# A change to a kernel

A Trainium2 kernel in raw Bass. Each change is traced through the code before it is run; then its result is given, and at the end why.

## The inputs

From the reference program:

~~~python
kernel_name = 'mk_perceiver_d1_seqx_r2_53ed5f'
~~~

The reference program's inputs, by name, type and shape:

~~~text
x: float32 [8, 64, 512]
ctx_1024: float32 [8, 1601, 512]
L0_xattn_Wq: float32 [512, 512]
L0_xattn_bq: float32 [512]
L0_xattn_Wk: float32 [512, 512]
L0_xattn_bk: float32 [512]
L0_xattn_Wv: float32 [512, 512]
L0_xattn_bv: float32 [512]
L0_xattn_Wo: float32 [512, 512]
L0_xattn_bo: float32 [512]
L0_attn_Wl: float32 [512, 512]
L0_attn_Wr: float32 [512, 512]
L0_attn_att_l: float32 [1, 64]
L0_attn_att_r: float32 [1, 64]
L0_attn_Wf: float32 [512, 512]
L0_attn_ln_gamma: float32 [512]
L0_attn_ln_beta: float32 [512]
L0_ffn_router_w: float32 [8, 512]
L0_ffn_router_b: float32 [8]
L0_ffn_w1: float32 [8, 4096, 512]
L0_ffn_b1: float32 [8, 4096]
L0_ffn_w2: float32 [8, 512, 2048]
L0_ffn_b2: float32 [8, 512]
~~~

## The kernel

This version passes the check below. Parts that the changes do not touch are left out, as marked.

~~~python
import concourse.bass as bass
from concourse import mybir
from contextlib import ExitStack
F32 = mybir.dt.float32
I32 = mybir.dt.int32
U32 = mybir.dt.uint32
ALU = mybir.AluOpType
ACT = mybir.ActivationFunctionType
AX = mybir.AxisListType
P = 128
B, S, D = 8, 64, 512
KEYS = 1601
TOK = B * S
T = TOK // P
KD = D // P
JF = KEYS // P
REST = KEYS - JF * P
J = JF + 1
H, HD = 8, 64
E, FF = 8, 2048
M2 = FF // P
W = 64
CH_MAX = 2 * TOK // W + E
PAIRS = B // 2
NC = (KEYS + 511) // 512
NCOLS = [min(512, KEYS - n * 512) for n in range(NC)]
PIECES = 4
SCALE = 1.0 / float(D / 16) ** 0.5
EPS = 1e-5
LOWEST = -3.0e38
class Order:
    def __init__(self, eng, sem, base=0):
        self.eng, self.sem, self.base, self.n = eng, sem, base, 0
    def step(self, ins):
        self.n += 1
        ins.then_inc(self.sem, 1)
        return self.n
    def settle(self, n=None):
        self.eng.wait_ge(self.sem, self.base + (self.n if n is None else n))
    def link(self, ins):
        self.step(ins)
        self.settle()
def perceiver_layer(nc, x, ctx_in, ctxT_in_, wq, bq, wk, bk, wv, bv, wo, bo, wl, wr, att_l, att_r, wf, gamma, beta,
                    rw, rb, w1, b1, w2, b2, out):
    es = ExitStack()
    def sem(name):
        return es.enter_context(nc.semaphore(name))
# ... lines 48 to 54 stand in the diff
        base_i = es.enter_context(nc.sbuf_tensor("base_i", [P, E + 1], I32))
        dest_i = es.enter_context(nc.sbuf_tensor("dest_i", [P, 2, T], I32))
        rows_in = nc.dram_tensor("rows_in", [(CH_MAX + 2) * W, D], F32, kind="Internal").ap()
        rows_out = nc.dram_tensor("rows_out", [(CH_MAX + 2) * W, D], F32, kind="Internal").ap()
        def area(start, *shape):
# ... lines 60 to 66 stand in the diff
            names = "abcd"[:len(shape)]
            return v.rearrange(f"p ({' '.join(names)}) -> p {' '.join(names)}",
                               **dict(zip(names[1:], shape[1:])))
        W1A, W2A, W1B = 0, NW1, NW1 + NW2
        w1buf = [area(W1A, PIECES, 2, KD, 512), area(W1B, PIECES, 2, KD, 512)]
        w2buf = area(W2A, M2, D)
        NT = 2 * KD * KEYS
# ... lines 74 to 141 stand in the diff
        cnt, chs, basef = take(E), take(E), take(E + 1)
        cmp7, cmp9 = take(E, 7), take(E + 1, E)
        endC = at
        at = shared
        b1_s = [take(PIECES, 512) for _ in range(2)]
        cols = take(D)
        b2_s = [cols[0:W, :], take(D)[0:W, :]]
        yrow = cols[W:P, :]
        xg = take(D)[0:W, :]
        xgT = take(KD, W)
        glu = [xn[:, 2, :], take(512)]
# ... lines 153 to 189 stand in the diff
        zero_ok, filled = sem("zero_ok"), sem("filled")
        scattered = sem("scattered")
        w1_in = [[sem(f"w1_in{i}_{n}") for n in range(PIECES)] for i in range(2)]
        w2_in = [sem(f"w2_in{n}") for n in range(2)]
        bias_in = [sem(f"bias_in{i}") for i in range(2)]
# ... lines 195 to 200 left out
        passed = {e.engine: sem(f"passed_{n}") for n, e in (("pe", nc.tensor), ("pool", nc.gpsimd), ("dve", nc.vector))}
        block = es.enter_context(nc.Block())
        def hold(eng, sem_, value):
            eng.wait_ge(sem_, value)
            eng.sem_inc(passed[eng.engine], 1)
        def chunk_range(eng, e):
            lo = eng.value_load(base_i[0:1, bass.ds(e, 1)], min_val=0, max_val=CH_MAX - 1)
            hi = eng.value_load(base_i[0:1, bass.ds(e + 1, 1)], min_val=1, max_val=CH_MAX)
            return lo, hi
# ... lines 210 to 216 stand in the diff
                o_ = n * 2 * KD * 512
                w_ = 2 * KD * NCOLS[n]
                sp.dma_start(ctxT[n].rearrange("p a k c -> p (a k c)"),
                             ctxT_in_[bass.ds(i, 1), :, o_:o_ + w_].rearrange("o p c -> (o p) c")).then_inc(ctxT_in[n], 16)
            def load_rows(i):
                for a_ in range(2):
                    rows = ctx_in[bass.ds(i * 2 + a_, 1), :, :].rearrange("o k d -> (o k) d")
                    sp.dma_start(ctx[a_][:, 0:JF, :],
                                 rows[0:JF * P, :].rearrange("(p j) d -> p j d", j=JF)).then_inc(ctx_in_s, 16)
# ... lines 226 to 234 stand in the diff
                    sp.wait_ge(sc_done, i * NC + (n + 1 - NC))
                    load_turned(i, n)
                sp.wait_ge(av_done, i)
                load_rows(i)
            def load_biases(e, r):
                for a_ in range(2):
                    sp.dma_start(b1_s[r][a_ * W:(a_ + 1) * W, :, :].rearrange("p q c -> p (q c)"),
                                 b1[bass.ds(e, 1), a_, :].rearrange("o c -> (o c)").partition_broadcast(W)).then_inc(bias_in[r], 16)
                sp.dma_start(b2_s[r], b2[bass.ds(e, 1), :].rearrange("o c -> (o c)").partition_broadcast(W)).then_inc(bias_in[r], 16)
# ... lines 244 to 248 left out
            def load_down(e):
                for n in range(2):
                    sp.dma_start(w2buf[:, n * (M2 // 2):(n + 1) * (M2 // 2), :].rearrange("p m d -> p (m d)"),
                                 w2[bass.ds(e, 1), :, n * (NW2 // 2):(n + 1) * (NW2 // 2)].rearrange("o p c -> (o p) c"))\
                      .then_inc(w2_in[n], 16)
            sp.wait_ge(av_done, PAIRS)
# ... lines 255 to 266 stand in the diff
                    _, hi = chunk_range(sp, ep * 2 + r)
                    sp.wait_ge(down_done, hi)
                    load_down(ep * 2 + (r + 1))
                    sp.wait_ge(yrow_ok, hi)
                    load_biases(ep * 2 + (r + 2), r)
                    load_weights(ep * 2 + (r + 2), r)
            _, hi = chunk_range(sp, E - 2)
            sp.wait_ge(down_done, hi)
# ... lines 275 to 280 left out
        def _(pool):
# ... lines 282 to 301 left out
            o.link(g.affine_select(out=place, in_=place, compare_op=ALU.not_equal, fill=1.0, base=-S,
                                   pattern=[[-1, S]], channel_multiplier=1))
            for i in range(2):
# ... lines 305 to 344 stand in the diff
            for k in range(2):
                for t in range(T):
                    pool.indirect_dma_start(
                        out=rows_in, out_offset=bass.IndirectOffsetOnAxis(ap=dest_i[:, k, t:t + 1].bitcast(U32), axis=0),
                        in_=xn[:, t, :], in_offset=None).then_inc(scattered, 16)
            pool.wait_ge(gate_ok, 1)
            pool.wait_ge(scattered, 16 * 2 * T)
# ... lines 352 to 363 left out
            for t in range(T):
                for k in range(2):
                    pool.indirect_dma_start(
                        out=got[:, k, t, :], out_offset=None, in_=rows_out,
                        in_offset=bass.IndirectOffsetOnAxis(ap=dest_i[:, k, t:t + 1].bitcast(U32), axis=0)).then_inc(got_in[t], 16)
        @block.scalar
        def _(act):
            a = nc.scalar
            for dst, src in ((bq_s, bq), (bk_s, bk), (bv_s, bv)):
                act.dma_start(dst, src).then_inc(small_in, 16)
            act.dma_start(rw_s, rw).then_inc(small_in, 16)
            act.dma_start(bo_s, bo.partition_broadcast(P)).then_inc(wide_in, 16)
# ... lines 376 to 381 stand in the diff
                             ACT.Copy).then_inc(xnT_ok, 1)
            act.wait_ge(small_in, 16 * 7)
            for m in range(KD):
                act.wait_ge(q_done, m + 1)
                a.activation(qT[:, m, :], bank[(0, 1, 6, 7)[m]][:, :], ACT.Identity,
                             bias=bq_s[:, m:m + 1]).then_inc(qT_ok, 1)
            for m in range(KD):
                act.wait_ge(qk_done, m + 1)
# ... lines 390 to 433 stand in the diff
                for u in range(2):
                    act.wait_ge(lin_ok, c * 2 + (u + 1))
                    a.activation(glu[u], glu[u], ACT.Silu).then_inc(silu_ok, 1)
                    act.wait_ge(hidt_done, c * 2 + (u + 1))
                    a.activation(hidT[:, u, :, :], bank[5 + u][:, :].rearrange("p (c n) -> p c n", c=4),
                                 ACT.Copy).then_inc(hidT_ok, 1)
        @block.tensor
        def _(pe):
            mm = nc.tensor.matmul
            def tr(dst, src, n=P):
                return nc.tensor.transpose(dst, src, ident[0:n, 0:n])
            def blocks(dst, lhs, rhs):
                for k in range(KD):
                    ins = mm(dst, lhs(k), rhs(k), start=(k == 0), stop=(k == KD - 1))
                return ins
            pe.wait_ge(const_ok, 1)
            for t in range(T):
                pe.wait_ge(xn_ok, t + 1)
                for k in range(KD):
                    ins = tr(bank[2 + t][:, k * P:(k + 1) * P], xn[:, t, k * P:(k + 1) * P])
# ... lines 454 to 462 left out
                    .then_inc(qk_done, 1)
            for t in range(T):
                ins = blocks(bank[0][:, t:t + 1], lambda k: qT[:, k, t * P:(t + 1) * P], lambda k: bk_s[:, k:k + 1])
# ... lines 466 to 558 stand in the diff
                mm(bank[5][:, t * E:(t + 1) * E], below, both[:, t, :], start=True, stop=(t == 0))
                for u in range(t):
                    mm(bank[5][:, t * E:(t + 1) * E], ones, both[:, u, :], start=False, stop=(u == t - 1))
            for t in range(T):
                ins = mm(bank[5][:, T * E:(T + 1) * E], ones, both[:, t, :], start=(t == 0), stop=(t == T - 1))
            ins.then_inc(rank_done, 1)
            def turn_rows(n):
                hold(pe, xg_in, n)
                for k in range(KD):
                    ins = tr(bank[7][:, k * W:(k + 1) * W], xg[:, k * P:(k + 1) * P], W)
                ins.then_inc(xgt_done, 1)
            def up(r, q):
                for k in range(KD):
                    for a_ in range(2):
                        ins = mm(bank[q][a_ * W:(a_ + 1) * W, :], xgT[:, k, :], w1buf[r][:, q, a_, k, :],
# ... lines 574 to 607 left out
                            down(1, n)
        @block.vector
# ... lines 610 to 711 stand in the diff
            o.link(v.tensor_tensor(lg, bank[4][:, 0:T * E].rearrange("p (t e) -> p t e", t=T), wideT(rb_s), ALU.add))
            def pick(src, best, hot):
# ... lines 714 to 775 left out
def kernel(**inputs):
# ... lines 777 to 785 left out
    b1 = a["L0_ffn_b1"].reshape(E, 2, 2, 2, 512)
# ... lines 787 to 810 left out
    ins, args = {}, []
    for name, arr in arrays.items():
        arr = np.ascontiguousarray(arr)
        ins[f"in_{name}"] = arr
        args.append(nc.dram_tensor(f"in_{name}", arr.shape, mybir.dt.from_np(arr.dtype), kind="ExternalInput").ap())
    args.append(nc.dram_tensor("out", (TOK, D), F32, kind="ExternalOutput").ap())
# ... lines 817 to 819 left out
~~~

## The check

Each version is built for the chip and then run in the instruction-level simulator with its race detector on. The run must end, and the outputs must be finite and agree with the reference within bounds. A version can fail by a data race, a semaphore race, a deadlock, NaN or inf, wrong values, a read of memory that it has not written, or a refusal by the build. The simulator fills memory that was never written with NaN and refuses most reads of bytes that still belong to an earlier tile.

## Change 1, to the kernel above

~~~diff
--- before.py
+++ after.py
@@ -48,7 +48,7 @@
     with es:
         NW1 = M2 * 2 * KD * P
         NW2 = M2 * D
-        NARENA = 53100
+        NARENA = 53184
         arena = es.enter_context(nc.sbuf_tensor("arena", [P, NARENA], F32))
         psum = es.enter_context(nc.psum_tensor("psum", [P, 8 * 512], F32))
         bank = [psum[:, i * 512:(i + 1) * 512] for i in range(8)]
@@ -60,7 +60,7 @@
             n = 1
             for s in shape:
                 n *= s
-            assert start + n <= NARENA
+            assert start + n <= NARENA, start + n
             v = arena[:, start:start + n]
             if len(shape) == 1:
                 return v
@@ -74,68 +74,54 @@
         NCTX = J * D
         ctxT = [area(n * 2 * KD * 512, 2, KD, NCOLS[n]) for n in range(NC)]
         ctx = [area(NT + i * NCTX, J, D) for i in range(2)]
-        at = NT
-        wq_s = area(at, KD, D)
-        wk_s = area(at + KD * D, KD, D)
-        xnT = area(at + 2 * KD * D, KD, TOK)
-        qT = area(at + 3 * KD * D, KD, TOK)
-        NB = KD * D
-        att_tmp = area(W1B, 4, 512)
-        assert NT + 2 * NCTX <= W1B + 2048
-        at = W1B + 2048
-        wv_s, wo_s, wl_s, wr_s, wf_s = (area(at + i * NB, KD, D) for i in range(5))
-        aT = area(at + 5 * NB, KD, TOK)
-        qkT = area(at + 6 * NB, KD, TOK)
-        vT = qkT
-        hT = aT
-        fr = wv_s.rearrange("p k d -> p (k d)").rearrange("p (t d) -> p t d", t=T)
-        hsT = vT
-        xT = hT
-        assert 7 * NB + 2048 <= NW1
-        at = W1B + NW1
+        at = NT + 2 * NCTX
         def take(*shape):
             nonlocal at
-            v = area(at, *shape)
             n = 1
-            for s in shape:
-                n *= s
+            for d_ in shape:
+                n *= d_
             at += n
-            return v
+            return area(at - n, *shape)
+        wv_s, wo_s, wl_s, wr_s, wf_s = (take(KD, D) for _ in range(5))
+        wq_s, wk_s, xnT, qT = wl_s, wr_s, wf_s, wo_s
+        qkT = take(KD, TOK)
+        x2T = qkT
+        pr = take(KEYS)
+        bo_s = pr[:, 0:D]
+        ao = take(D)
+        place = take(S)
+        same = take(P)
+        zeros = take(P)
+        assert at <= W1B + NW1, at
+        at = W1B + NW1
         xres = take(T, D)
         xn = take(T, D)
-        h_nat = xn
         ident = take(P)
-        ones = take(P)
-        same = take(P)
-        below = take(P)
-        place = take(S)
-        bq_s, bk_s, bv_s = take(KD), take(KD), take(KD)
-        iota = take(E)
-        over = take(7)
-        tri = take(E + 1, E)
-        rb_s = take(E)
-        rw_s = take(KD, E)
-        attl_s, attr_s = take(HD), take(HD)
-        stats, mv, rstd = take(T, 6), take(T, 2), take(T)
-        half = take(1)
         gate = take(2, T)
         shared = at
-        pr = take(KEYS)
-        prT = take(J, P)
+        gamma_s, beta_s = take(D), take(D)
         qp = take(KD, P)
-        ao = take(D)
+        v_nat, vT, h_nat, hT, fr, att_p = take(D), take(KD, P), take(D), take(KD, P), take(D), take(D)
+        wide = [take(D) for _ in range(2)]
+        yn, hsT = fr, vT
+        aT = hT
+        ones = take(P)
+        below = take(P)
+        bq_s, bk_s, bv_s = take(KD), take(KD), take(KD)
+        iota, over, tri = take(E), take(7), take(E + 1, E)
+        rb_s, rw_s = take(E), take(KD, E)
+        attl_s, attr_s = take(HD), take(HD)
+        stats, mv, rstd, half = take(T, 6), take(T, 2), take(T), take(1)
         bkq = take(T)
         bkq1, mx, mxr, nb, den, rec = (take(1) for _ in range(6))
-        bo_s = take(D)
-        zeros = take(D)
+        sl, sr, slm, srx = take(H), take(H), take(H), take(2)
+        lg = take(T, E)
+        over_prT = at
+        prT = take(J, P)
         endB = at
-        at = shared
-        lk = [take(D) for _ in range(2)]
-        spread = [take(2, H, S) for _ in range(1)][0]
-        gamma_s, beta_s = take(D), take(D)
-        sl, sr, slm, srx = take(T, H), take(T, H), take(T, H), take(2)
-        mxl = take(P)
-        lg, eq, cand, oh1, oh2, lg2, both, rank = (take(T, E) for _ in range(8))
+        at = over_prT
+        mxl = wide[0][:, 0:P]
+        eq, cand, oh1, oh2, lg2, both, rank = (take(T, E) for _ in range(7))
         top = take(2, T)
         idx, ew, wsum = take(T), take(T), take(T)
         dst_f = take(2, T)
@@ -153,37 +139,36 @@
         hid = [xn[:, 3, :], take(512)]
         hidT = xn[:, 0:2, :].rearrange("p u (c n) -> p u c n", c=4)
         endD = at
-        print("SBUF floats", endB, endC, endD)
         assert max(endB, endC, endD) <= NARENA, (endB, endC, endD)
         got = area(W1A, 2, T, D)
-        x_in = sem("x_in")
+        x_in = [sem(f"x_in{t}") for t in range(T)]
         wqk_in = sem("wqk_in")
         small_in = sem("small_in")
-        wide_in = sem("wide_in")
+        wide_in, gb_in = sem("bo_in"), sem("gamma_beta_in")
         ctxT_in = [sem(f"ctxT_in{n}") for n in range(NC)]
         ctx_in_s = sem("ctx_in")
         wc_in = sem("wc_in")
         const_ok = sem("const_ok")
         p_order, v_order, a_order = sem("p_order"), sem("v_order"), sem("a_order")
-        rstd_ok = sem("rstd_ok")
-        var_ok = sem("var_ok")
-        xn_ok = sem("xn_ok")
-        xb_ok = sem("xb_ok")
+        var_ok = [sem(f"var{n}_ok") for n in range(4)]
+        rstd_ok = [sem(f"rstd{n}_ok") for n in range(4)]
+        xn_ok, xb_ok = sem("xn_ok"), sem("xb_ok")
         xt_done, xnT_ok = sem("xt_done"), sem("xnT_ok")
         q_done, qT_ok = sem("q_done"), sem("qT_ok")
         qk_done, qkT_ok = sem("qk_done"), sem("qkT_ok")
         bkq_done, bkq_ok = sem("bkq_done"), sem("bkq_ok")
         qp_ok, sc_done, row_order, nb_ok, exp_ok = sem("qp_ok"), sem("sc_done"), sem("row_order"), sem("nb_ok"), sem("exp_ok")
-        prt_done, prt_act, prt_dve = sem("prt_done"), sem("prt_act"), sem("prt_dve")
+        prt_done, prT_ok = sem("prt_done"), sem("prT_ok")
         av_done, rec_ok, ao_ok, at_done, aT_ok = sem("av_done"), sem("rec_ok"), sem("ao_ok"), sem("at_done"), sem("aT_ok")
-        v_done, vT_ok = sem("v_done"), sem("vT_ok")
+        v_done, v_ok, vt_done, vT_ok = sem("v_done"), sem("v_ok"), sem("vt_done"), sem("vT_ok")
         o_done, x1_ok = sem("o_done"), sem("x1_ok")
         h_ok, ht_done, hT_ok = sem("h_ok"), sem("ht_done"), sem("hT_ok")
-        f_done, fr_ok = sem("f_done"), sem("fr_ok")
-        srs_ok, srT_done, mxl_ok, srm_done = sem("srs_ok"), sem("srT_done"), sem("mxl_ok"), sem("srm_done")
+        fl_done, fr_done, fr_ok = sem("fl_done"), sem("fr_done"), sem("fr_ok")
+        side_order, sr_ok, srT_done, mxl_ok, srm_done = sem("side_order"), sem("sr_ok"), sem("srT_done"), sem("mxl_ok"), sem("srm_done")
         spread_ok, st_done, arg_ok, pexp_ok = sem("spread_ok"), sem("st_done"), sem("arg_ok"), sem("pexp_ok")
         pden_done, pn_ok, hs_done, hsT_ok = sem("pden_done"), sem("pn_ok"), sem("hs_done"), sem("hsT_ok")
-        wf_done, yn_ok, x2_ok = sem("wf_done"), sem("yn_ok"), sem("x2_ok")
+        wf_done, yn_ok, g_order, x2_ok = sem("wf_done"), sem("yn_ok"), sem("g_order"), sem("x2_ok")
+        n_order, y_free = sem("n_order"), sem("y_free")
         xn2_ok, x2t_done, xT_ok = sem("xn2_ok"), sem("x2t_done"), sem("xT_ok")
         lg_done, top_ok, ew_ok, hot_ok, rank_done = sem("lg_done"), sem("top_ok"), sem("ew_ok"), sem("hot_ok"), sem("rank_done")
         base_ok, dest_ok, gate_ok = sem("base_ok"), sem("dest_ok"), sem("gate_ok")
@@ -210,7 +195,7 @@
         @block.sync
         def _(sp):
             for t in range(T):
-                sp.dma_start(xres[:, t, :], x[t * P:(t + 1) * P, :]).then_inc(x_in, 16)
+                sp.dma_start(xres[:, t, :], x[t * P:(t + 1) * P, :]).then_inc(x_in[t], 16)
             sp.dma_start(wq_s, wq).then_inc(wqk_in, 16)
             sp.dma_start(wk_s, wk).then_inc(wqk_in, 16)
             def load_turned(i, n):
@@ -226,9 +211,10 @@
                     sp.dma_start(ctx[a_][0:REST, JF, :], rows[JF * P:KEYS, :]).then_inc(ctx_in_s, 16)
             for n in range(NC):
                 load_turned(0, n)
+            load_rows(0)
+            sp.dma_start(wv_s, wv).then_inc(wc_in, 16)
             sp.wait_ge(bkq_done, 1)
-            load_rows(0)
-            for src, dst in ((wv, wv_s), (wo, wo_s), (wl, wl_s), (wr, wr_s), (wf, wf_s)):
+            for src, dst in ((wo, wo_s), (wl, wl_s), (wr, wr_s), (wf, wf_s)):
                 sp.dma_start(dst, src).then_inc(wc_in, 16)
             with sp.Fori(1, PAIRS) as i:
                 for n in range(NC):
@@ -255,12 +241,7 @@
             load_weights(0, 0)
             load_down(0)
             sp.wait_ge(lg_done, T)
-            sp.wait_ge(pn_ok, T)
             load_weights(1, 1)
-            sp.wait_ge(gate_ok, 1)
-            sp.wait_ge(scattered, 16 * 2 * T)
-            load_biases(0, 0)
-            load_biases(1, 1)
             sp.wait_ge(base_ok, 1)
             with sp.Fori(0, E // 2 - 1) as ep:
                 for r in range(2):
@@ -305,40 +286,47 @@
                 o.link(g.memset(same[i * S:(i + 1) * S, i * S:(i + 1) * S], 1.0))
             for e in range(1, E + 1):
                 o.link(g.memset(tri[:, e, 0:e], 1.0))
-            o.settle()
             g.memset(zeros, 0.0).then_inc(const_ok, 1)
-            pool.wait_ge(const_ok, 1)
-            for n in range((CH_MAX + 2) * W // P):
-                pool.dma_start(rows_in[n * P:(n + 1) * P, :], zeros).then_inc(filled, 16)
-                pool.dma_start(rows_out[n * P:(n + 1) * P, :], zeros).then_inc(filled, 16)
-            def layer_rstd(n):
-                pool.wait_ge(var_ok, n + 1)
-                g.tensor_tensor(rstd[:, n % T:n % T + 1], mv[:, n % T, 1:2], half, ALU.pow).then_inc(rstd_ok, 1)
+            def layer_rstd(kind, n, col):
+                pool.wait_ge(var_ok[kind], n + 1)
+                g.tensor_tensor(rstd[:, col:col + 1], mv[:, col, 1:2], half, ALU.pow).then_inc(rstd_ok[kind], 1)
             for n in range(T):
-                layer_rstd(n)
+                layer_rstd(0, n, n)
             pool.wait_ge(wide_in, 16)
             for t in range(T):
                 pool.wait_ge(xn_ok, t + 1)
                 g.tensor_tensor(xres[:, t, :], xres[:, t, :], bo_s, ALU.add).then_inc(xb_ok, 1)
             def queries(i):
                 g.tensor_copy(qp, qkT[:, :, bass.ds(i * P, P)]).then_inc(qp_ok, 1)
+            def tile_rows(ap, t):
+                return ap[:, bass.ds(t, 1), :].rearrange("p o d -> p (o d)")
+            def tile_c(t, more):
+                layer_rstd(1, t, 1)
+                if more:
+                    pool.wait_ge(sc_done, t * NC + 2 * NC)
+                    queries(t + 2)
+                layer_rstd(2, t, 2)
+                og = Order(pool, g_order, t * 2)
+                pool.wait_ge(yn_ok, t + 1)
+                og.link(g.tensor_tensor(yn, yn, gamma_s, ALU.mult))
+                og.link(g.tensor_tensor(yn, yn, beta_s, ALU.add))
+                rows = tile_rows(xres, t)
+                g.tensor_tensor(rows, rows, yn, ALU.add).then_inc(x2_ok, 1)
+                layer_rstd(3, t, 3)
             pool.wait_ge(qkT_ok, KD)
             queries(0)
-            with pool.Fori(1, PAIRS) as i:
-                pool.wait_ge(sc_done, i * NC)
-                queries(i)
-            for n in range(T, 3 * T):
-                layer_rstd(n)
-            for t in range(T):
-                pool.wait_ge(yn_ok, t + 1)
-                if t == 0:
-                    pool.wait_ge(wide_in, 48)
-                buf = xn[:, t, :]
-                o.link(g.tensor_tensor(buf, buf, gamma_s, ALU.mult))
-                o.link(g.tensor_tensor(buf, buf, beta_s, ALU.add))
-                g.tensor_tensor(xres[:, t, :], xres[:, t, :], buf, ALU.add).then_inc(x2_ok, 1)
-            for n in range(3 * T, 4 * T):
-                layer_rstd(n)
+            pool.wait_ge(sc_done, NC)
+            queries(1)
+            pool.wait_ge(gb_in, 32)
+            with pool.Fori(0, PAIRS - 2) as t:
+                tile_c(t, True)
+            tile_c(PAIRS - 2, False)
+            pool.wait_ge(const_ok, 1)
+            wide_zeros = zeros.unsqueeze(1).to_broadcast([P, KD, P])
+            for n in range((CH_MAX + 2) * W // P):
+                for table in (rows_in, rows_out):
+                    pool.dma_start(table[n * P:(n + 1) * P, :].rearrange("p (k c) -> p k c", k=KD), wide_zeros).then_inc(filled, 16)
+            tile_c(PAIRS - 1, False)
             pool.wait_ge(filled, 32 * ((CH_MAX + 2) * W // P))
             pool.wait_ge(dest_ok, 1)
             pool.wait_ge(xn2_ok, T)
@@ -376,6 +364,8 @@
             act.dma_start(rb_s, rb.partition_broadcast(P)).then_inc(small_in, 16)
             act.dma_start(attl_s, att_l.partition_broadcast(P)).then_inc(small_in, 16)
             act.dma_start(attr_s, att_r.partition_broadcast(P)).then_inc(small_in, 16)
+            act.dma_start(gamma_s, gamma.partition_broadcast(P)).then_inc(gb_in, 16)
+            act.dma_start(beta_s, beta.partition_broadcast(P)).then_inc(gb_in, 16)
             for t in range(T):
                 act.wait_ge(xt_done, t + 1)
                 a.activation(xnT[:, :, t * P:(t + 1) * P], bank[2 + t][:, :].rearrange("p (k c) -> p k c", k=KD),
@@ -390,44 +380,62 @@
                 a.activation(qkT[:, m, :], bank[2 + m][:, :], ACT.Copy).then_inc(qkT_ok, 1)
             act.wait_ge(bkq_done, 1)
             a.activation(bkq, bank[0][:, 0:T], ACT.Copy).then_inc(bkq_ok, 1)
-            with act.Fori(0, PAIRS) as i:
+            def wide_exp(i):
                 act.wait_ge(nb_ok, i + 1)
                 a.activation(pr, psum[:, 0:KEYS], ACT.Exp, bias=nb, scale=SCALE, accum_out=den).then_inc(exp_ok, 1)
-                for n in (0, 2):
+            def turned_exps(i):
+                for n in range(NC):
                     act.wait_ge(prt_done, i * NC + (n + 1))
-                    a.activation(prT[:, 4 * n:4 * n + 4, :], bank[4][:, :].rearrange("p (j c) -> p j c", j=4),
-                                 ACT.Copy).then_inc(prt_act, 1)
-                act.wait_ge(at_done, i + 1)
-                a.activation(aT[:, :, bass.ds(i * P, P)], bank[7][:, :].rearrange("p (k c) -> p k c", k=KD),
-                             ACT.Copy).then_inc(aT_ok, 1)
-            act.wait_ge(aT_ok, PAIRS)
-            act.dma_start(gamma_s, gamma.partition_broadcast(P)).then_inc(wide_in, 16)
-            act.dma_start(beta_s, beta.partition_broadcast(P)).then_inc(wide_in, 16)
-            for m in range(KD):
-                act.wait_ge(v_done, m + 1)
-                a.activation(vT[:, m, :], bank[m][:, :], ACT.Identity, bias=bv_s[:, m:m + 1]).then_inc(vT_ok, 1)
-            for t in range(T):
-                act.wait_ge(ht_done, t + 1)
-                a.activation(hT[:, :, t * P:(t + 1) * P], bank[t][:, :].rearrange("p (k c) -> p k c", k=KD),
-                             ACT.Copy).then_inc(hT_ok, 1)
-            for t in range(T):
-                act.wait_ge(f_done, 2 * t + 2)
-                a.activation(fr[:, t, :], bank[t][:, :], ACT.Copy).then_inc(fr_ok, 1)
-            for t in range(T):
+                    if n < NC - 1:
+                        ins = a.activation(prT[:, 4 * n:4 * n + 4, :], bank[n].rearrange("p (j c) -> p j c", j=4), ACT.Copy)
+                    else:
+                        ins = a.activation(prT[0:REST, JF, :], bank[n][0:REST, 0:P], ACT.Copy)
+                    ins.then_inc(prT_ok, 1)
+            def turned(dst, src, done, n, ok):
+                act.wait_ge(done, n)
+                a.activation(dst, src.rearrange("p (k c) -> p k c", k=KD), ACT.Copy).then_inc(ok, 1)
+            def values(t):
+                act.wait_ge(v_done, t + 1)
+                a.activation(v_nat, bank[5], ACT.Copy).then_inc(v_ok, 1)
+                act.wait_ge(vt_done, t + 1)
+                for k in range(KD):
+                    ins = a.activation(vT[:, k, :], bank[6][:, k * P:(k + 1) * P], ACT.Identity, bias=bv_s[:, k:k + 1])
+                ins.then_inc(vT_ok, 1)
+                turned(hT, bank[5], ht_done, t + 1, hT_ok)
+            def right_side(t):
+                act.wait_ge(fr_done, t + 1)
+                a.activation(fr, bank[7], ACT.Copy).then_inc(fr_ok, 1)
+            def heads(t):
                 act.wait_ge(arg_ok, t + 1)
-                a.activation(att_tmp[:, t, :], att_tmp[:, t, :], ACT.Exp).then_inc(pexp_ok, 1)
-            for t in range(T):
-                for b2_ in range(2):
-                    act.wait_ge(hs_done, 2 * t + b2_ + 1)
-                    a.activation(hsT[:, :, t * P + b2_ * S:t * P + (b2_ + 1) * S],
-                                 bank[4 + 2 * (t % 2) + b2_][:, 0:KD * S].rearrange("p (k c) -> p k c", k=KD),
-                                 ACT.Copy).then_inc(hsT_ok, 1)
-            for t in range(T):
-                act.wait_ge(x2t_done, t + 1)
-                a.activation(xT[:, :, t * P:(t + 1) * P], bank[t][:, :].rearrange("p (k c) -> p k c", k=KD),
-                             ACT.Copy).then_inc(xT_ok, 1)
+                a.activation(att_p, att_p, ACT.Exp).then_inc(pexp_ok, 1)
+                act.wait_ge(hs_done, t + 1)
+                for b_ in range(2):
+                    ins = a.activation(hsT[:, :, b_ * S:(b_ + 1) * S], bank[6 + b_][:, 0:KD * S].rearrange("p (k c) -> p k c", k=KD), ACT.Copy)
+                ins.then_inc(hsT_ok, 1)
+            wide_exp(0)
+            turned_exps(0)
+            turned(aT, bank[7], at_done, 1, aT_ok)
+            with act.Fori(1, PAIRS) as i:
+                values(i - 1)
+                wide_exp(i)
+                right_side(i - 1)
+                turned_exps(i)
+                heads(i - 1)
+                turned(aT, bank[7], at_done, i + 1, aT_ok)
+            values(PAIRS - 1)
+            right_side(PAIRS - 1)
+            heads(PAIRS - 1)
+            for t in range(T):
+                turned(x2T[:, :, t * P:(t + 1) * P], bank[(0, 1, 2, 3)[t]], x2t_done, t + 1, xT_ok)
             act.wait_ge(top_ok, 1)
             a.activation(ew, ew, ACT.Exp).then_inc(ew_ok, 1)
+            act.wait_ge(gate_ok, 1)
+            act.wait_ge(scattered, 16 * 2 * T)
+            for e in range(2):
+                for a_ in range(2):
+                    act.dma_start(b1_s[e][a_ * W:(a_ + 1) * W, :, :].rearrange("p q c -> p (q c)"),
+                                  b1[e, a_, :].partition_broadcast(W)).then_inc(bias_in[e], 16)
+                act.dma_start(b2_s[e], b2[e, :].partition_broadcast(W)).then_inc(bias_in[e], 16)
             act.wait_ge(base_ok, 1)
             total = act.value_load(base_i[0:1, E:E + 1], min_val=1, max_val=CH_MAX)
             with act.Fori(0, total) as c:
@@ -466,93 +474,110 @@
             ins.then_inc(bkq_done, 1)
             pe.wait_ge(qkT_ok, KD)
             pe.wait_ge(bkq_ok, 1)
-            with pe.Fori(0, PAIRS) as i:
-                hold(pe, qp_ok, i + 1)
-                for n in range(NC):
-                    hold(pe, ctxT_in[n], i * 16 + 16)
-                    for k in range(KD):
-                        for a_ in range(2):
-                            ins = mm(psum[a_ * S:(a_ + 1) * S, n * 512:n * 512 + NCOLS[n]], qp[:, k, a_ * S:(a_ + 1) * S],
-                                     ctxT[n][:, a_, k, :], start=(k == 0), stop=(k == KD - 1))
-                    ins.then_inc(sc_done, 1)
+            def scores(i, n):
+                hold(pe, ctxT_in[n], i * 16 + 16)
+                for k in range(KD):
+                    for a_ in range(2):
+                        ins = mm(psum[a_ * S:(a_ + 1) * S, n * 512:n * 512 + NCOLS[n]], qp[:, k, a_ * S:(a_ + 1) * S],
+                                 ctxT[n][:, a_, k, :], start=(k == 0), stop=(k == KD - 1))
+                ins.then_inc(sc_done, 1)
+            def turn_exps(i):
                 hold(pe, exp_ok, i + 1)
                 for n in range(NC):
-                    if n >= 2:
-                        hold(pe, (prt_act, prt_dve)[n % 2], i * 2 + 1)
                     for j in range(4 * n, min(4 * n + 4, J)):
                         w_ = REST if j == JF else P
-                        ins = tr(bank[4 + n % 2][0:w_, (j % 4) * P:(j % 4 + 1) * P], pr[:, j * P:j * P + w_])
+                        ins = tr(bank[n][0:w_, (j % 4) * P:(j % 4 + 1) * P], pr[:, j * P:j * P + w_])
                     ins.then_inc(prt_done, 1)
-                hold(pe, ctx_in_s, i * 64 + 64)
-                for j in range(J):
+            def weigh(i, js):
+                for j in js:
+                    if j == 0:
+                        hold(pe, ctx_in_s, i * 64 + 64)
                     if j % 4 == 0:
-                        n = j // 4
-                        hold(pe, (prt_act, prt_dve)[n % 2], i * 2 + (n // 2 + 1))
+                        hold(pe, prT_ok, i * NC + (j // 4 + 1))
                     w_ = REST if j == JF else P
                     for a_ in range(2):
-                        ins = mm(bank[6][a_ * S:(a_ + 1) * S, :], prT[0:w_, j, a_ * S:(a_ + 1) * S], ctx[a_][0:w_, j, :],
+                        ins = mm(bank[4][a_ * S:(a_ + 1) * S, :], prT[0:w_, j, a_ * S:(a_ + 1) * S], ctx[a_][0:w_, j, :],
                                  start=(j == 0), stop=(j == J - 1))
-                ins.then_inc(av_done, 1)
-                hold(pe, ao_ok, i + 1)
+                    if j == J - 1:
+                        ins.then_inc(av_done, 1)
+            def turn(dst, src, ok, n, done):
+                hold(pe, ok, n)
                 for k in range(KD):
-                    ins = tr(bank[7][:, k * P:(k + 1) * P], ao[:, k * P:(k + 1) * P])
-                ins.then_inc(at_done, 1)
-            pe.wait_ge(aT_ok, PAIRS)
+                    ins = tr(dst[:, k * P:(k + 1) * P], src[:, k * P:(k + 1) * P])
+                ins.then_inc(done, 1)
+            def project(dst, lhsT, w_, ok, n, done):
+                hold(pe, ok, n)
+                blocks(dst, lambda k: lhsT[:, k, :], lambda k: w_[:, k, :]).then_inc(done, 1)
+            def step_bc(i, b, c):
+                t = i - 1
+                if b:
+                    hold(pe, qp_ok, i + 1)
+                    scores(i, 0)
+                if c:
+                    hold(pe, y_free, t + 1)
+                    project(bank[5], aT, wv_s, aT_ok, t + 1, v_done)
+                if b:
+                    scores(i, 1)
+                if c:
+                    turn(bank[6], v_nat, v_ok, t + 1, vt_done)
+                if b:
+                    scores(i, 2)
+                if c:
+                    project(bank[7], vT, wo_s, vT_ok, t + 1, o_done)
+                if b:
+                    scores(i, 3)
+                if c:
+                    turn(bank[5], h_nat, h_ok, t + 1, ht_done)
+                    project(bank[6], hT, wl_s, hT_ok, t + 1, fl_done)
+                    blocks(bank[7], lambda k: hT[:, k, :], lambda k: wr_s[:, k, :]).then_inc(fr_done, 1)
+                if b:
+                    turn_exps(i)
+                if c:
+                    hold(pe, sr_ok, t + 1)
+                    tr(bank[5][0:H, 0:P], sr).then_inc(srT_done, 1)
+                if b:
+                    weigh(i, range(0, 2))
+                if c:
+                    hold(pe, mxl_ok, t + 1)
+                    mm(bank[5][:, 256:256 + H], mxl[0:H, :], ident[0:H, 0:H], start=True, stop=True).then_inc(srm_done, 1)
+                if b:
+                    weigh(i, range(2, 5))
+                if c:
+                    hold(pe, spread_ok, t + 1)
+                    for n in range(2):
+                        ins = mm(bank[6 + n], same, wide[n], start=True, stop=True)
+                    ins.then_inc(st_done, 1)
+                if b:
+                    weigh(i, range(5, 8))
+                if c:
+                    hold(pe, pexp_ok, t + 1)
+                    mm(bank[5], same, att_p, start=True, stop=True).then_inc(pden_done, 1)
+                if b:
+                    weigh(i, range(8, 10))
+                if c:
+                    hold(pe, pn_ok, t + 1)
+                    for h in range(H):
+                        for b_ in range(2):
+                            q = (h % 2) * HD
+                            ins = mm(bank[6 + b_][q:q + HD, (h // 2) * S:(h // 2 + 1) * S],
+                                     fr[b_ * S:(b_ + 1) * S, h * HD:(h + 1) * HD],
+                                     att_p[b_ * S:(b_ + 1) * S, h * S:(h + 1) * S], start=True, stop=True)
+                    ins.then_inc(hs_done, 1)
+                if b:
+                    weigh(i, range(10, J))
+                if c:
+                    project(bank[5], hsT, wf_s, hsT_ok, t + 1, wf_done)
+                if b:
+                    turn(bank[7], ao, ao_ok, i + 1, at_done)
+            step_bc(0, True, False)
             pe.wait_ge(wc_in, 16 * 5)
-            for m in range(KD):
-                blocks(bank[m][:, :], lambda k: wv_s[:, k, m * P:(m + 1) * P], lambda k: aT[:, k, :]).then_inc(v_done, 1)
-            pe.wait_ge(vT_ok, KD)
-            for t in range(T):
-                blocks(bank[4 + t][:, :], lambda k: vT[:, k, t * P:(t + 1) * P], lambda k: wo_s[:, k, :]).then_inc(o_done, 1)
-            for t in range(T):
-                pe.wait_ge(h_ok, t + 1)
-                for k in range(KD):
-                    ins = tr(bank[t][:, k * P:(k + 1) * P], h_nat[:, t, k * P:(k + 1) * P])
-                ins.then_inc(ht_done, 1)
-            for t in range(T):
-                pe.wait_ge(hT_ok, t + 1)
-                blocks(bank[4 + t][:, :], lambda k: hT[:, k, t * P:(t + 1) * P], lambda k: wl_s[:, k, :]).then_inc(f_done, 1)
-                blocks(bank[t][:, :], lambda k: hT[:, k, t * P:(t + 1) * P], lambda k: wr_s[:, k, :]).then_inc(f_done, 1)
-            for t in range(T):
-                pe.wait_ge(srs_ok, t + 1)
-                tr(bank[4 + t][0:H, 0:P], sr[:, t, :]).then_inc(srT_done, 1)
-                pe.wait_ge(mxl_ok, t + 1)
-                mm(bank[4 + t][:, 256:256 + H], mxl[0:H, :], ident[0:H, 0:H], start=True, stop=True).then_inc(srm_done, 1)
-            def self_scores(t):
-                pe.wait_ge(spread_ok, t + 1)
-                if t == 0:
-                    pe.wait_ge(fr_ok, T)
-                mm(bank[0][:, :], same, spread[:, 0, :, :].rearrange("p h n -> p (h n)"), start=True, stop=True)
-                mm(bank[1][:, :], same, spread[:, 1, :, :].rearrange("p h n -> p (h n)"), start=True, stop=True).then_inc(st_done, 1)
-            def self_weigh(t):
-                pe.wait_ge(pexp_ok, t + 1)
-                mm(bank[2 + t % 2][:, :], same, att_tmp[:, t, :], start=True, stop=True).then_inc(pden_done, 1)
-                pe.wait_ge(pn_ok, t + 1)
-                if t >= 2:
-                    pe.wait_ge(hsT_ok, 2 * (t - 1))
-                for b_ in range(2):
-                    for h in range(H):
-                        q = (h % 2) * HD
-                        ins = mm(bank[4 + 2 * (t % 2) + b_][q:q + HD, (h // 2) * S:(h // 2 + 1) * S],
-                                 fr[b_ * S:(b_ + 1) * S, t, h * HD:(h + 1) * HD],
-                                 att_tmp[b_ * S:(b_ + 1) * S, t, h * S:(h + 1) * S], start=True, stop=True)
-                    ins.then_inc(hs_done, 1)
-            self_scores(0)
-            for t in range(T):
-                if t + 1 < T:
-                    self_scores(t + 1)
-                self_weigh(t)
-            for t in range(T):
-                pe.wait_ge(hsT_ok, 2 * t + 2)
-                blocks(bank[t][:, :], lambda k: hsT[:, k, t * P:(t + 1) * P], lambda k: wf_s[:, k, :]).then_inc(wf_done, 1)
-            for t in range(T):
-                pe.wait_ge(xn2_ok, t + 1)
-                for k in range(KD):
-                    ins = tr(bank[t][:, k * P:(k + 1) * P], xn[:, t, k * P:(k + 1) * P])
-                ins.then_inc(x2t_done, 1)
-            for t in range(T):
+            with pe.Fori(1, PAIRS) as i:
+                step_bc(i, True, True)
+            step_bc(PAIRS, False, True)
+            for t in range(T):
+                turn(bank[t], xn[:, t, :], xn2_ok, t + 1, x2t_done)
                 pe.wait_ge(xT_ok, t + 1)
-                blocks(bank[4][:, t * E:(t + 1) * E], lambda k: xT[:, k, t * P:(t + 1) * P], lambda k: rw_s[:, k, :])\
+                blocks(bank[4][:, t * E:(t + 1) * E], lambda k: x2T[:, k, t * P:(t + 1) * P], lambda k: rw_s[:, k, :])\
                     .then_inc(lg_done, 1)
             pe.wait_ge(hot_ok, 1)
             for t in range(T):
@@ -610,102 +635,123 @@
         def _(dve):
             v = nc.vector
             o = Order(dve, v_order)
-            def norm_stats(n, src):
-                t = n % T
-                o.link(v.bn_stats(stats[:, t, :], src))
-                o.link(v.bn_aggr(mv[:, t, :], stats[:, t, :]))
-                v.tensor_scalar(mv[:, t, 1:2], mv[:, t, 1:2], EPS, None, ALU.add).then_inc(var_ok, 1)
-            def normalise(n, dst, src):
-                t = n % T
-                dve.wait_ge(rstd_ok, n + 1)
-                return v.tensor_scalar(dst, src, mv[:, t, 0:1], rstd[:, t:t + 1], ALU.subtract, ALU.mult)
-            for t in range(T):
-                if t == 0:
-                    dve.wait_ge(x_in, 16 * T)
-                norm_stats(t, xres[:, t, :])
-            for t in range(T):
-                normalise(t, xn[:, t, :], xres[:, t, :]).then_inc(xn_ok, 1)
-            dve.wait_ge(bkq_ok, 1)
-            with dve.Fori(0, PAIRS) as i:
+            def norm_stats(kind, col, src, oc):
+                dve.sem_inc(passed[dve.engine], 1)
+                oc.link(v.bn_stats(stats[:, col, :], src))
+                dve.sem_inc(passed[dve.engine], 1)
+                oc.link(v.bn_aggr(mv[:, col, :], stats[:, col, :]))
+                v.tensor_scalar(mv[:, col, 1:2], mv[:, col, 1:2], EPS, None, ALU.add).then_inc(var_ok[kind], 1)
+            def normalise(kind, n, col, dst, src):
+                dve.wait_ge(rstd_ok[kind], n + 1)
+                return v.tensor_scalar(dst, src, mv[:, col, 0:1], rstd[:, col:col + 1], ALU.subtract, ALU.mult)
+            for t in range(T):
+                dve.wait_ge(x_in[t], 16)
+                norm_stats(0, t, xres[:, t, :], o)
+                if t:
+                    normalise(0, t - 1, t - 1, xn[:, t - 1, :], xres[:, t - 1, :]).then_inc(xn_ok, 1)
+            normalise(0, T - 1, T - 1, xn[:, T - 1, :], xres[:, T - 1, :]).then_inc(xn_ok, 1)
+            def tile_rows(ap, t):
+                return ap[:, bass.ds(t, 1), :].rearrange("p o d -> p (o d)")
+            def row_max(i):
                 ob = Order(dve, row_order, i * 3)
                 ob.link(v.tensor_copy(bkq1, bkq[:, bass.ds(i, 1)]))
-                dve.wait_ge(sc_done, i * NC + NC)
+                hold(dve, sc_done, i * NC + NC)
                 ob.link(v.tensor_reduce(mx, psum[:, 0:KEYS], AX.X, ALU.max))
                 ob.link(v.tensor_tensor(mxr, mx, bkq1, ALU.add))
                 v.tensor_scalar(nb, bkq1, mxr, SCALE, ALU.subtract, ALU.mult).then_inc(nb_ok, 1)
+            def row_recip(i):
                 dve.wait_ge(exp_ok, i + 1)
                 v.reciprocal(rec, den).then_inc(rec_ok, 1)
-                for n in (1, 3):
-                    dve.wait_ge(prt_done, i * NC + (n + 1))
-                    if n == 1:
-                        v.tensor_copy(prT[:, 4:8, :], bank[5][:, :].rearrange("p (j c) -> p j c", j=4)).then_inc(prt_dve, 1)
-                    else:
-                        v.tensor_copy(prT[0:REST, JF, :], bank[5][0:REST, 0:P]).then_inc(prt_dve, 1)
-                dve.wait_ge(av_done, i + 1)
-                dve.wait_ge(rec_ok, i + 1)
-                v.tensor_scalar(ao, bank[6][:, :], rec, None, ALU.mult).then_inc(ao_ok, 1)
-            for t in range(T):
-                dve.wait_ge(o_done, t + 1)
-                dve.wait_ge(xb_ok, t + 1)
-                o.link(v.tensor_tensor(xres[:, t, :], bank[4 + t][:, :], xres[:, t, :], ALU.add))
-                norm_stats(T + t, xres[:, t, :])
-                normalise(T + t, xn[:, t, :], xres[:, t, :]).then_inc(h_ok, 1)
-            for t in range(T):
-                for side, (att, dst) in enumerate(((attl_s, sl), (attr_s, sr))):
-                    tmp = lk[side]
-                    if side:
-                        dve.wait_ge(fr_ok, t + 1)
-                        o.link(v.scalar_tensor_tensor(out=tmp, in0=fr[:, t, :], scalar=0.01, in1=fr[:, t, :],
-                                                      op0=ALU.mult, op1=ALU.max))
-                    else:
-                        dve.wait_ge(f_done, 2 * t + 1)
-                        o.link(v.tensor_scalar(tmp, bank[4 + t][:, :], 0.01, None, ALU.mult))
-                        o.link(v.tensor_tensor(tmp, bank[4 + t][:, :], tmp, ALU.max))
-                    th = tmp.rearrange("p (h d) -> p h d", h=H)
-                    o.link(v.tensor_tensor(th, th, att.unsqueeze(1).to_broadcast([P, H, HD]), ALU.mult))
-                    ins = v.tensor_reduce(dst[:, t, :], th, AX.X, ALU.add)
-                    if side:
-                        ins.then_inc(srs_ok, 1)
-                    else:
-                        o.step(ins)
-            o.settle()
-            for t in range(T):
+            def attended(i):
+                hold(dve, av_done, i + 1)
+                hold(dve, rec_ok, i + 1)
+                v.tensor_scalar(ao, bank[4], rec, None, ALU.mult).then_inc(ao_ok, 1)
+            def add_cross(t):
+                on = Order(dve, n_order, t * 9)
+                hold(dve, o_done, t + 1)
+                rows = tile_rows(xres, t)
+                on.link(v.tensor_tensor(rows, bank[7], rows, ALU.add))
+                norm_stats(1, 1, rows, on)
+                normalise(1, t, 1, h_nat, rows).then_inc(h_ok, 1)
+            def side(t, n):
+                os_ = Order(dve, side_order, t * 10 + 4 * n)
+                tmp = wide[n]
+                if n:
+                    dve.wait_ge(fr_ok, t + 1)
+                    os_.link(v.scalar_tensor_tensor(out=tmp, in0=fr, scalar=0.01, in1=fr, op0=ALU.mult, op1=ALU.max))
+                else:
+                    dve.wait_ge(fl_done, t + 1)
+                    os_.link(v.tensor_scalar(tmp, bank[6], 0.01, None, ALU.mult))
+                    os_.link(v.tensor_tensor(tmp, bank[6], tmp, ALU.max))
+                th = tmp.rearrange("p (h d) -> p h d", h=H)
+                att = (attl_s, attr_s)[n]
+                os_.link(v.tensor_tensor(th, th, att.unsqueeze(1).to_broadcast([P, H, HD]), ALU.mult))
+                ins = v.tensor_reduce((sl, sr)[n], th, AX.X, ALU.add)
+                if n:
+                    ins.then_inc(sr_ok, 1)
+                else:
+                    os_.link(ins)
+            def spread_left(t):
+                os_ = Order(dve, side_order, t * 10 + 6)
                 dve.wait_ge(srT_done, t + 1)
-                o.link(v.tensor_reduce(srx[0:H, :], bank[4 + t][0:H, 0:P].rearrange("h (b m) -> h b m", b=2), AX.X, ALU.max))
+                os_.link(v.tensor_reduce(srx[0:H, :], bank[5][0:H, 0:P].rearrange("h (b m) -> h b m", b=2), AX.X, ALU.max))
                 v.tensor_copy(mxl[0:H, :].rearrange("h (b m) -> h b m", b=2),
                               srx[0:H, :].unsqueeze(2).to_broadcast([H, 2, S])).then_inc(mxl_ok, 1)
                 dve.wait_ge(srm_done, t + 1)
-                o.link(v.tensor_tensor(slm[:, t, :], sl[:, t, :], bank[4 + t][:, 256:256 + H], ALU.add))
-            def spread_left(t):
-                if t:
-                    dve.wait_ge(st_done, t)
-                wide = place.unsqueeze(1).to_broadcast([P, H, S])
-                o.link(v.tensor_tensor(spread[:, 0, :, :], sl[:, t, :].unsqueeze(2).to_broadcast([P, H, S]), wide, ALU.mult))
-                v.tensor_tensor(spread[:, 1, :, :], slm[:, t, :].unsqueeze(2).to_broadcast([P, H, S]), wide, ALU.mult)\
+                os_.link(v.tensor_tensor(slm, sl, bank[5][:, 256:256 + H], ALU.add))
+                mask = place.unsqueeze(1).to_broadcast([P, H, S])
+                os_.link(v.tensor_tensor(wide[0].rearrange("p (h n) -> p h n", h=H), sl.unsqueeze(2).to_broadcast([P, H, S]), mask, ALU.mult))
+                v.tensor_tensor(wide[1].rearrange("p (h n) -> p h n", h=H), slm.unsqueeze(2).to_broadcast([P, H, S]), mask, ALU.mult)\
                     .then_inc(spread_ok, 1)
-            spread_left(0)
-            for t in range(T):
+            def exponents(t):
+                os_ = Order(dve, side_order, t * 10 + 9)
                 dve.wait_ge(st_done, t + 1)
-                dst = att_tmp[:, t, :]
-                o.link(v.tensor_tensor(dst.rearrange("p (h n) -> p h n", h=H),
-                                       bank[0][:, :].rearrange("p (h n) -> p h n", h=H),
-                                       sr[:, t, :].unsqueeze(2).to_broadcast([P, H, S]), ALU.add))
-                v.tensor_tensor(dst, dst, bank[1][:, :], ALU.subtract).then_inc(arg_ok, 1)
-                if t + 1 < T:
-                    dve.wait_ge(arg_ok, t + 1)
-                    spread_left(t + 1)
+                os_.link(v.tensor_tensor(att_p.rearrange("p (h n) -> p h n", h=H), bank[6].rearrange("p (h n) -> p h n", h=H),
+                                         sr.unsqueeze(2).to_broadcast([P, H, S]), ALU.add))
+                v.tensor_tensor(att_p, att_p, bank[7], ALU.subtract).then_inc(arg_ok, 1)
+            def shares(t):
+                on = Order(dve, n_order, t * 9 + 3)
                 dve.wait_ge(pden_done, t + 1)
-                o.link(v.reciprocal(lk[t % 2], bank[2 + t % 2][:, :]))
-                v.tensor_tensor(dst, dst, lk[t % 2], ALU.mult).then_inc(pn_ok, 1)
-            for t in range(T):
+                on.link(v.reciprocal(wide[0], bank[5]))
+                v.tensor_tensor(att_p, att_p, wide[0], ALU.mult).then_inc(pn_ok, 1)
+            def add_self(t):
+                on = Order(dve, n_order, t * 9 + 4)
                 dve.wait_ge(wf_done, t + 1)
-                o.link(v.tensor_tensor(xn[:, t, :], bank[t][:, :], xn[:, t, :], ALU.add))
-                norm_stats(2 * T + t, xn[:, t, :])
-                normalise(2 * T + t, xn[:, t, :], xn[:, t, :]).then_inc(yn_ok, 1)
-            for t in range(T):
-                dve.wait_ge(x2_ok, t + 1)
-                norm_stats(3 * T + t, xres[:, t, :])
-                normalise(3 * T + t, xn[:, t, :], xres[:, t, :]).then_inc(xn2_ok, 1)
+                on.link(v.tensor_tensor(yn, bank[5], h_nat, ALU.add))
+                dve.sem_inc(y_free, 1)
+                norm_stats(2, 2, yn, on)
+                normalise(2, t, 2, yn, yn).then_inc(yn_ok, 1)
+                hold(dve, x2_ok, t + 1)
+                rows = tile_rows(xres, t)
+                norm_stats(3, 3, rows, on)
+                normalise(3, t, 3, tile_rows(xn, t), rows).then_inc(xn2_ok, 1)
+            dve.wait_ge(bkq_ok, 1)
+            dve.wait_ge(small_in, 16 * 7)
+            dve.sem_inc(y_free, 1)
+            row_max(0)
+            row_recip(0)
+            attended(0)
+            dve.wait_ge(xb_ok, T)
+            with dve.Fori(1, PAIRS) as i:
+                t = i - 1
+                add_cross(t)
+                row_max(i)
+                side(t, 0)
+                row_recip(i)
+                side(t, 1)
+                spread_left(t)
+                exponents(t)
+                shares(t)
+                attended(i)
+                add_self(t)
+            t = PAIRS - 1
+            add_cross(t)
+            side(t, 0)
+            side(t, 1)
+            spread_left(t)
+            exponents(t)
+            shares(t)
+            add_self(t)
             dve.wait_ge(lg_done, T)
             wideE = lambda ap: ap.unsqueeze(2).to_broadcast([P, T, E])
             wideT = lambda ap: ap.unsqueeze(1).to_broadcast([P, T, E])
~~~

### Trace

1. Hunks in order.
 - `NARENA` 53100 → 53184; the assert gains a message.
 - The layout is rewritten: `wv_s..wf_s`, `qkT`, `pr`, `ao`, `place`, `same`, `zeros` follow the context, under `W1B + NW1`; `zeros` shrinks from D to P columns. New aliases: `wq_s=wl_s`, `wk_s=wr_s`, `xnT=wf_s`, `qT=wo_s`, `x2T=qkT`, `bo_s` in `pr`, `yn=fr`, `mxl` in `wide[0]`; `hsT=vT` and `aT=hT` are kept.
 - Semaphores: `x_in`, `var_ok`, `rstd_ok` become lists; `gb_in`, `y_free`, `n_order`, `side_order`, `g_order` and others are new.
 - sync: `load_rows(0)` and `wv` come earlier; the waits on `pn_ok`, `gate_ok`, `scattered` and the first biases go.
 - Pool: `tile_c` is new; the table fill moves late, between tiles 2 and 3.
 - scalar, tensor, vector: self-attention is pipelined per tile with the next pair's cross-attention.

2. Space. NW1 = 16384, NW2 = 8192, so W1B = 24576 and W1B+NW1 = 40960. NT = 12808, NCTX = 6656, so `at` starts at 26120. Five weights reach 36360, `qkT` 38408, `pr` 40009, `ao` 40521, `place` 40585, `same` 40713, `zeros` 40841, under 40960. From 40960: `shared` = 45192, `over_prT` = 51452, `endB` = 53116. The arena is 53184*4 = 212736 bytes; `base_i` adds 36 and `dest_i` 32, giving 212804, or 212864 if each is padded to 64. The Trainium skill's SBUF page leaves about 208 KiB = 212992. It fits.

3. Order bases. `n_order` per tile: `add_cross` 1+2 = 3, `shares` starts at 3 and adds 1, `add_self` starts at 4 and adds 1+2+2 = 5; total 9, matching `t * 9`. `side_order`: 4, then 2, then 3 from base 6, then 1 from base 9; total 10. `g_order`: 2. `row_order`: 3. At t = 0, a middle tile and t = 3 every settle value is reached only by its own link.

4. Can the loop deadlock? Trip i = 1: PE scores piece 0 needs `qp_ok` 2, which Pool gives from `queries(1)` after `sc_done` 4. V needs `y_free` 1, from DVE before its loop. Pool holds rstd kind 1, then waits `sc_done` 8; the PE reaches `scores(1, 3)` without `h_ok`, so that count comes. `wide_exp(1)` needs `nb_ok` 2, which follows `add_cross(0)` and the scores. `fr_ok` follows `wide_exp`, `sr` follows `fr_ok`, and the PE has issued `turn_exps` before waiting `sr_ok`. The last trip is alike, and the epilogue drops the b parts on every engine. `tile_c` runs 0, 1 with queries 2, 3, then 2 and 3 without. No cycle.

5. PSUM. Bank 5 carries v, h turned, `sr` turned, `srm`, `pden`, wf. Each reuse waits on `h_ok` (following `v_ok`), `sr_ok` (after `hT_ok`), `mxl_ok`, `pexp_ok`, `pn_ok`, `y_free`. Is the wf read finished before the next v? `y_free` is raised after `on.link(v.tensor_tensor(yn, bank[5], h_nat, ALU.add))` settles, so yes. Banks 6 and 7: `vT_ok`, `h_ok`, `spread_ok` and `pn_ok` separate readers from writers, and `project(bank[5], hsT, ...)` waits `hsT_ok` before `ao` is turned into bank 7. Banks 0-3 are rewritten by `turn_exps` only after `exp_ok`. The hs matmuls put b_ = 0 and b_ = 1, two row tiles, in separate banks. The open `weigh` group sits alone in bank 4.

6. SBUF aliases. `wo..wf` are loaded after `bkq_done`, when the PE has finished with `wk_s`, `xnT` and `qT`. `bo_s` is read by Pool before `queries(0)`, which precedes the scores and thus `wide_exp(0)`. `yn` is overwritten by `fr` of the next tile only after `h_ok`, issued behind DVE's `x2_ok` hold. `prT` is rewritten after `at_done` of the previous pair. `hT` over `aT` follows the PE's v projection. All of these have an edge.

7. Counts and operands. `small_in` still gets seven DMAs; `wide_in` gets one and Pool waits 16; `gb_in` gets two and Pool waits 32. Each new DVE instruction has at most one PSUM input, and Pool touches SBUF only.

8. Weight loads over the attention area. `load_weights(0, 0)` and `load_down(0)` cover 0..24576 after `av_done` 4, which covers `ctxT` and `ctx`. `load_weights(1, 1)` covers `w1buf[1]`, 24576..40960, after only `sp.wait_ge(lg_done, T)`. Who may still be reading there? `qkT`/`x2T`, `wf_s`, `pr`, `ao`, `same`: PE readers before `lg_done`, so ordered. `place`: DVE, before the last `spread_ok`. The other four weights have PE readers before `lg_done` too, so that leaves `zeros`, 40713..40841.

9. Readers of `zeros`: `pool.dma_start(table[n * P:(n + 1) * P, :]..., wide_zeros).then_inc(filled, 16)`, 13 trips of two tables, 26 DMAs, each writing 256 KiB and reading all 128 columns. They are issued after `tile_c(PAIRS - 2, False)` and before `tile_c(PAIRS - 1, False)`. The only wait on their end is `pool.wait_ge(filled, 32 * ...)`, after tile 3's Pool work.

10. Does any path to `lg_done` = 4 pass through that wait? `lg_done` 4 comes from the last logits matmul, which waits `xT_ok` 4, `x2t_done` 4, `xn2_ok` 4, then DVE's `normalise(3, 3, ...)` on `rstd_ok[3]` 4, from Pool's `tile_c(3)`. That Pool code is issued after the fill DMAs but does not wait for them. Issue is not completion: the Trainium skill's DMA page gives the completion semaphore as the only order a kernel author has, and says nothing orders DMAs across the 16 engines. So the sync DMA that writes the last piece of `w1buf[1]` is unordered with the fill reads of `zeros`. The waits dropped from sync would not have covered it either, since they stood after this load; in the earlier layout `zeros` lay above W1B+NW1. The body of `load_weights` is left out, so the claim rests on the printed waits around its call.

11. Remaining places. The first biases now come from scalar after `gate_ok` and `scattered`; their bytes, 45192..50312, lie below `over_prT`, so the routing scratch is untouched. The fill itself is drained before the scatters.

12. Forecast. One fault stands: `load_weights(1, 1)` overwrites `zeros` with no edge from `filled`. A detector working by order should report it whatever the timing. If the fills happened to end early the values would still be right, so the race comes ahead of wrong values.

Verdict before the run: it fails with a data race (chance of passing: 20 in 100).

### Result

The version failed with a data race.

~~~text
RaceCondition: Single-core race (core 0)
WRITE(arena) without proper synchronization with prior op READ(arena) that updates filled to 416, but this WRITE only waited on filled >= 0. Both are SDMA packets (numbered per (queue, engine) ring, over the whole run, in the order their producers registered them): prior is packets on SWDGE queue 0 (qPoolDynamic) engines 0,1,2,3,4,5,6,7,8,9,10,11,12,13,14,15 (#25 on engine 0); current is packets on HWDGE queue of SP (qSPDynamicHW) engines 0,1,2,3,4,5,6,7,8,9,10,11,12,13,14,15 (#52 on engine 0): different DMA queues, and nothing but a waited semaphore orders packets across queues. Remedy: wait  [cut]
Prior Instruction I-529 :  PL DMACopy out=[dt.float32@rows_out_set+786432:[[128, 512], [1, 1], [1, 128]]] in=[dt.float32@arena_set+40713:[[53184, 128], [0, 4], [1, 128]]] queue=qPoolDynamic mode=Copy oob_is_err=True cce_op=AluOpType.bypass single_packet=False ant_dge_precooked=False  update:S[filled]+=16
Current Instruction I-147 :  SP DMACopy out=[dt.float32@arena_set+36864:[[53184, 128], [1, 4096]]] in=[dt.float32@in_w1_set+2109440:[[16384, 128], [1, 4096]]] queue=qSPDynamicHW mode=Copy oob_is_err=True cce_op=AluOpType.bypass single_packet=False ant_dge_precooked=True  update:S[w1_in1_3]+=16
~~~

## Trying a fix

Step 10 already found it. Prior I-529 is the Pool fill reading `zeros` at 40713; current I-147 is the SP load of 4096 floats from 36864, incrementing w1_in1_3. The wait seen is filled >= 0; 416 is 13 trips by 32. Only `load_weights(1, 1)` needs that count.

~~~diff
--- before.py
+++ after.py
@@ -242,4 +242,5 @@
             load_down(0)
             sp.wait_ge(lg_done, T)
+            sp.wait_ge(filled, 32 * ((CH_MAX + 2) * W // P))
             load_weights(1, 1)
             sp.wait_ge(base_ok, 1)
~~~

All 26 fill DMAs add 16 each, so the wait for 416 puts every read of `zeros` before the load over it. Pool issues the fills ahead of its last tile and they need nothing from this part of sync, so no cycle arises. The layout is unchanged. The remaining risk is a second race among the rewritten aliases, above all where the first expert's biases and scratch reuse the attention area, since the run stopped at the first fault. Chance of passing: 82 in 100.

The patched version passed the check.

The run confirms, in the simulator and not on a chip, that the patched version has no race or other failure. The wait cures the fault. It holds back more than the fault needs: SP holds all four pieces of `w1buf[1]`, though only the last, from 36864, covers `zeros`; a wait before that piece alone would do. "Only `load_weights(1, 1)` needs that count" is false: Pool's own `pool.wait_ge(filled, 32 * ((CH_MAX + 2) * W // P))` needs it before the scatters.

## Why change 1 failed

The deciding rule, in the Trainium skill's DMA page, is that a waited completion semaphore orders a DMA after an earlier one on another queue, and the earlier one's issue does not. In the earlier kernel `load_weights(1, 1)` stood after the same `lg_done` wait, but `zeros` was taken after `shared`, above `W1B + NW1`, out of its reach.

On a chip a late fill could store weights in place of zeros. The routed rows are scattered into `rows_in` after the fills end, so it may reach only padding rows; parts of the chunk loop are left out, so harm to the output is unclear. Not run.

The trace in hindsight. Steps 8 to 10 decided it, and the message confirms the pair that they name.

One side remark in step 10 is false: "The waits dropped from sync would not have covered it either, since they stood after this load". Only the `gate_ok` and `scattered` waits stood after it; `sp.wait_ge(pn_ok, T)` stood before `load_weights(1, 1)`. It would not have covered the fills either, as `pn_ok` comes from DVE's `shares`.

Step 10 rested on the left-out body of `load_weights`; the message settles that no wait on `filled` hides there. The patched version's pass settles, for the simulator, that the space sum, order bases, deadlock and alias steps hid no other failure. The trace named no second fault.

To carry over. When a re-layout moves the source buffer of a DMA fill under a region loaded later, check that the load comes after a wait for the fill's full completion count, made by the loading queue itself or by another engine whose later signal the loading queue waits for; a wait on compute issued after the fills does not by itself include it.
